# A change to a kernel

A Trainium2 kernel in raw Bass. Each change is traced through the code before it is run; then its result is given, and at the end why.

## The inputs

The reference program's inputs, by name, type and shape:

~~~text
x: float32 [6250, 256]
src: int32 [200000]
dst: int32 [200000]
edge_weight: float32 [200000]
L0_gnn_weight: float32 [256, 256]
L0_gnn_bias: float32 [256]
L0_mix_Wq: float32 [256, 256]
L0_mix_bq: float32 [256]
L0_mix_Wk: float32 [256, 256]
L0_mix_bk: float32 [256]
L0_mix_Wv: float32 [256, 256]
L0_mix_bv: float32 [256]
L0_mix_Wo: float32 [256, 256]
L0_mix_bo: float32 [256]
L0_mix_W1: float32 [256, 1024]
L0_mix_b1: float32 [1024]
L0_mix_W2: float32 [1024, 256]
L0_mix_b2: float32 [256]
L0_mix_ln1_g: float32 [256]
L0_mix_ln1_b: float32 [256]
L0_mix_ln2_g: float32 [256]
L0_mix_ln2_b: float32 [256]
L0_ffn_gamma: float32 [256]
L0_ffn_beta: float32 [256]
L0_ffn_Wr: float32 [256, 8]
L0_ffn_br: float32 [8]
L0_ffn_W1: float32 [8, 256, 512]
L0_ffn_b1: float32 [8, 512]
L0_ffn_W2: float32 [8, 512, 256]
L0_ffn_b2: float32 [8, 256]
~~~

## The kernel

This version passes the check below. Parts that the changes do not touch are left out, as marked.

~~~python
import concourse.bass as bass
from concourse import mybir
from contextlib import ExitStack
F32 = mybir.dt.float32
BF16 = mybir.dt.bfloat16
F16 = mybir.dt.float16
F32R = mybir.dt.float32r
I32 = mybir.dt.int32
U32 = mybir.dt.uint32
ALU = mybir.AluOpType
ACT = mybir.ActivationFunctionType
AX = mybir.AxisListType.X
ds = bass.ds
P = 128
N = 6250
NE = 200000
D = 256
KC = D // P
NH = 8
DH = D // NH
FF = 1024
FC = FF // P
E = 8
H = 512
HC = H // P
EPS = 1e-5
NB = -(-N // P)
LASTN = N - (NB - 1) * P
GB = 4
FULL = NB // GB
assert NB == FULL * GB + 1
EDGE_COLS = NE // P
TAILE = NE - P * EDGE_COLS
JT = 7
CH = 8
STREAMS = 2
BATCH = JT * CH
NQ = -(-(EDGE_COLS + 1) // BATCH)
ECP = NQ * BATCH
PAIRS = NQ // 2
assert NQ == 2 * PAIRS and PAIRS == FULL + 2
NOWHERE = 60 * P
KEPT = 12
RUN = 16
KP = 104
NF = 6
RECW = 8
assert (JT * P + NB * (RUN - 1)) // RUN <= KP
DUP = JT
MROWS = NB + DUP
assert MROWS == 56
ROOM = STREAMS * (RUN - 1)
HALF = 8
UNITS = HALF // 2
NG = (NE + NB * (ROOM + P - 1)) // P
STEPS_G = -(-NG // HALF)
NG = STEPS_G * HALF
ROWS = 4
HOTS = 3
AHEAD_HOT = HOTS - 1
AHEAD_LOW = AHEAD_HOT + 1
WIN = 8
NWIN = -(-STEPS_G // WIN)
NPART = 4
WT = WIN * HALF
NSLOT = NG * P
assert NG % NPART == 0 and NG // NPART <= 512
ZERO_DMAS = 14
assert NSLOT * RECW % (P * ZERO_DMAS) == 0
ZW0 = NSLOT * RECW // (P * ZERO_DMAS)
DUMP = 2048
assert KP * RUN <= DUMP
KV_LAST = (NB - 1) * 5 // 6
BEGIN = KV_LAST + 2
EVERY = 12
LOADED = BEGIN + FULL * EVERY + 12
assert BEGIN + FULL * EVERY + 16 < STEPS_G
def kv_step(b):
    return b * 5 // 6
def kv_at(s):
    return [b for b in range(NB) if kv_step(b) == s]
def local(g, s):
    return s - (BEGIN + g * EVERY)
TOPK = 2
PT = 2 * P
CAP = NB * P + PT
NPAIR = (TOPK * NB * P + E * (PT - 1)) // PT
ZW = D + E + 4
TOK = D + E
RING = 5
AHEAD = RING - 1
STEP = 4
LEAD = 3
STEPS = FULL + 1 - LEAD
LAST = STEPS * STEP
ZB = 3
assert TOPK * GB * P == STEP * PT
assert TOPK * GB * P * (STEPS + LEAD - 1) - E * (PT - 1) > PT * (LAST - 1)
assert LAST < NPAIR <= P
def wait(eng, sem, value, passed=None):
    eng.wait_ge(sem, value)
def wait_apart(eng, sem, value, passed):
    eng.wait_ge(sem, value)
    eng.sem_inc(passed, 1)
class Chain:
    def __init__(self, eng, sem, passed=None):
        self.eng, self.sem, self.base, self.off, self.k, self.passed = eng, sem, 0, 0, 0, passed
    def __call__(self, ins, apart=False):
        self.k += 1
        ins.then_inc(self.sem, 1)
        (wait_apart if apart else wait)(self.eng, self.sem, self.off + (self.base + self.k), self.passed)
    def turn(self, i, per):
        self.base, self.off, self.k = self.base + self.k, i * per, 0
    def end_turn(self, per):
        assert self.k == per, (self.k, per)
    def after(self, turns, per):
        self.base, self.off, self.k = self.base + turns * per, 0, 0
# ... lines 118 to 128 left out
def over_sort(eng, chain, per, body):
    half = KEPT // 2
    body(0, GB, GB, 2)
    over_turns(eng, chain, 1, half - 1, per, lambda i: body(i, GB, GB, 2))
    body(half - 1, GB, GB, 1)
    over_turns(eng, chain, half, FULL - 1, per, lambda i: body(i, GB, GB, 0))
    body(FULL - 1, GB, 1, 0)
    body(FULL, 1, 0, 0)
    body(FULL + 1, 0, 0, 0)
SORT_SEQ = 36
def program(nc, x, src, dst, edge_weight, gnn_w, gnn_b, Wq, bq, Wk, bk, Wv, bv, Wo, bo,
            W1, b1, W2, b2, ln1_g, ln1_b, ln2_g, ln2_b, gamma, beta, Wr, br, eW1, eb1, eW2, eb2, out):
    support = nc.dram_tensor("support", (NB * P, D), F32).ap()
    slots = nc.dram_tensor("slots", (NSLOT + STREAMS * DUMP, RECW), BF16).ap()
    xnb = nc.dram_tensor("xnb", (NB * P, D), F32).ap()
    resid = nc.dram_tensor("resid", (NB * P, D), F32).ap()
    routed = nc.dram_tensor("routed", (E * CAP + PT, ZW), F32).ap()
    total = nc.dram_tensor("total", (NB * P + PT, D), F32).ap()
    ctx = ExitStack()
    with ctx:
        def sem(name):
            return ctx.enter_context(nc.semaphore(name))
        def alloc(stack, name, shape, dt=F32):
            return stack.enter_context(nc.sbuf_tensor(name, shape, dt))
# ... lines 153 to 157 left out
        ps = [ctx.enter_context(nc.psum_tensor(f"ps{i}", [P, 512], F32)) for i in range(8)]
# ... lines 159 to 188 left out
        before = alloc(sorting, "before", [P, JT, JT, CH], BF16)
# ... lines 190 to 259 left out
        R = alloc(early, "R", [P, NB + 1, D])
# ... lines 261 to 433 left out
        MIXW_DMAS = 18
        LATE_DMAS = 4
        SCAT_ALL = NQ * CH // STREAMS * 16
        STORES = 16 * (FULL + 1)
        EARLY = (3, 4, 6, 7)
        LATER = (5, 0, 1, 2)
        def flagged(q, k, kept):
            if kept:
                return flags[:, ds(q, 1), :].rearrange("p a (j b c) -> p (a j) b c", b=NB, c=CH)
            return onehot[k][:, :, :, :]
        def blocks(g):
            return GB if g < FULL else 1
        def stores_before(g, k):
            return 16 * len(range(k, g + 1, 3))
        def sends_before(g, k):
            return sum(16 * TOPK * blocks(n) for n in range(k, g + 1, ZB))
        def needed(k):
            return k + LEAD - 1 if k < STEPS else FULL
        block = ctx.enter_context(nc.Block())
        @block.sync
        def _(sp):
            split = P * EDGE_COLS
            sp.wait_ge(e_ready, 1)
            for buf, a in ((eb[:, :].bitcast(I32), src), (ea[:, :].bitcast(I32), dst), (ec[:, :], edge_weight)):
                sp.dma_start(buf[:, 0:EDGE_COLS], a[0:split].rearrange("(p j) -> p j", p=P)).then_inc(edges_in, 16)
                with nc.allow_non_contiguous_dma(reason="the edges left over, one a partition"):
                    sp.dma_start(buf[0:TAILE, EDGE_COLS:EDGE_COLS + 1], a[split:NE].rearrange("(p j) -> p j", j=1)).then_inc(edges_in, 16)
            def load_x(to, g, nb, done):
                if nb == GB:
                    sp.dma_start(to[:, :, :], x[ds(g * (GB * P), GB * P), :].rearrange("(t p) d -> p t d", p=P)).then_inc(done, 16)
                else:
                    sp.dma_start(to[0:LASTN, 0, :], x[FULL * GB * P:N, :]).then_inc(done, 16)
            load_x(xin, 0, GB, x_in)
# ... lines 467 to 490 left out
            def load_slots(w):
                n = min(WT, NG - w * WT)
                if w >= 2:
                    sp.wait_ge(conv_done, w - 1)
                sp.dma_start(raws[w % 2][:, 0:n, :], table[:, w * WT:w * WT + n, :]).then_inc(raw_in[w % 2], 16)
# ... lines 496 to 502 left out
            def load_rows(to, a, g, done):
                row = g * (GB * P)
                sp.dma_start(to[:, 0:blocks(g), :], a[row:row + blocks(g) * P, :].rearrange("(t p) d -> p t d", p=P)).then_inc(done, 16)
            def load_expert(e):
                for n, (w, chunks) in enumerate(((eW1, KC), (eW2, HC))):
                    sp.dma_start(w_all[:, e, n, :].rearrange("p (c n) -> p c n", c=chunks),
                                 w[e, :, :].rearrange("(c p) n -> p c n", p=P)).then_inc(weights_in, 16)
# ... lines 510 to 523 left out
            def store_resid(g):
                row = g * (GB * P)
                sp.wait_ge(mix_done, g + 1)
                sp.dma_start(resid[row:row + blocks(g) * P, :].rearrange("(t p) d -> p t d", p=P),
                             fin[:, 0:blocks(g), :]).then_inc(resid_stored, 16)
# ... lines 529 to 552 left out
            store_resid(FULL)
            def store_v(g):
                row = g * (GB * P)
                sp.wait_ge(v_done, g + 1)
                sp.dma_start(total[row:row + blocks(g) * P, :].rearrange("(t p) d -> p t d", p=P),
                             y[g % 3][:, 0:blocks(g), :]).then_inc(v_stored[g % 3], 16)
            def load_xb(g):
                if g <= FULL:
                    load_rows(xb[g % 2], xnb, g, xb_in[g % 2])
            def load_y(g):
                if g <= FULL:
                    sp.wait_ge(z_done, g - 2)
                    sp.wait_ge(v_stored[g % 3], stores_before(g - 3, g % 3))
                    load_rows(y[g % 3], resid, g, y_in[g % 3])
            store_v(0)
            load_xb(2)
            sp.wait_ge(resid_stored, STORES)
            sp.wait_ge(carried, NG)
            for e in LATER:
                load_expert(e)
            sp.dma_start(b2_b[:, :, :].rearrange("p e n -> p (e n)"), eb2.rearrange("e n -> (e n)").partition_broadcast(P)).then_inc(bias_in, 16)
            for g in range(1, LEAD + 1):
                store_v(g)
                load_xb(g + 2)
                load_y(g + 2)
            def load_pair(i):
                if i % STEP == 0 and i <= LAST:
                    sp.wait_ge(map_done, i // STEP + 1)
                    for k in range(ZB):
                        sp.wait_ge(z_sent[k], sends_before(needed(i // STEP), k))
                    if i == LAST:
                        sp.wait_ge(empty_in, 32)
                        sp.wait_ge(tail_sent, 16 * E)
                if i >= RING:
                    sp.wait_ge(y_added, 32 * (i - RING + 1))
                row = sp.value_load(row_i[0:1, i:i + 1], min_val=0, max_val=E * CAP)
                sp.dma_start(zt[i % RING][:, :, :], routed[ds(row, PT), :].rearrange("(t p) c -> p t c", p=P)).then_inc(zt_in[i % RING], 16)
            for i in range(AHEAD):
                load_pair(i)
            for i in range(NPAIR):
                k, j = i // STEP, i % STEP
                if i + AHEAD < NPAIR:
                    load_pair(i + AHEAD)
                if k + LEAD < FULL and j == 1:
                    store_v(k + LEAD + 1)
                    load_xb(k + LEAD + 3)
                if k + LEAD < FULL and j == 3:
                    load_y(k + LEAD + 3)
            sp.wait_ge(y_added, 32 * NPAIR)
            sp.dma_start(out, total[0:N, :]).then_inc(out_stored, 16)
            sp.wait_ge(out_stored, 16)
        @block.gpsimd
        def _(pool):
            seq = Chain(pool, pool_seq)
            pool.memset(zeros[:, :], 0.0).then_inc(z_ready, 1)
            pool.memset(ones_bf[:, :], 1.0)
            seq(pool.memset(ones[:, :], 1.0))
            seq(pool.memset(blank[:, :, :], 0.0))
            pool.iota(blank[:, :, 1], [[1, ZW0 // RECW]], base=0, channel_multiplier=0,
# ... lines 612 to 651 left out
            def pair(i, nb, nxt, kept):
                for k in range(2):
                    scatter(i * 2 + k, k)
# ... lines 655 to 681 left out
            pool.sem_inc(const_l, 1)
            pool.dma_start(routed[E * CAP:E * CAP + PT, :].rearrange("(t p) c -> p t c", p=P), empty[:, :, :]).then_inc(empty_in, 16)
            pool.dma_start(total[NB * P:NB * P + PT, :].rearrange("(p t) d -> p t d", t=2), empty[:, :, 0:D]).then_inc(empty_in, 16)
            def send(g, first, last):
                pool.wait_ge(place_done, g + 1)
                for n in range(first, min(last, TOPK * blocks(g))):
                    j, m = n // TOPK, n % TOPK
                    pool.indirect_dma_start(
                        out=routed, out_offset=bass.IndirectOffsetOnAxis(ap=pos_r[g % ZB][:, m, j:j + 1], axis=0),
                        in_=zx[g % ZB][:, j, :], in_offset=None).then_inc(z_sent[g % ZB], 16)
            def send_tails(first, last):
                pool.wait_ge(tail_done, 1)
                for e in range(first, last):
                    pool.indirect_dma_start(
                        out=routed, out_offset=bass.IndirectOffsetOnAxis(ap=tail_i[:, e:e + 1], axis=0),
                        in_=empty[:, :, :].rearrange("p t c -> p (t c)"), in_offset=None).then_inc(tail_sent, 16)
            def add_pair(i):
                if i % STEP == 0 and i <= LAST:
                    for k in range(3):
                        pool.wait_ge(v_stored[k], stores_before(needed(i // STEP), k))
                if i == 0:
                    pool.wait_ge(empty_in, 32)
                if i:
                    pool.wait_ge(y_added, 32 * i)
                pool.wait_ge(y_done, i + 1)
                for t in range(2):
                    pool.indirect_dma_start(
                        out=total, out_offset=bass.IndirectOffsetOnAxis(ap=zt[i % RING][:, t, TOK:TOK + 1].bitcast(I32), axis=0),
                        in_=y_w[i % 2][:, t, :], in_offset=None, compute_op=ALU.add).then_inc(y_added, 16)
            for g in range(LEAD):
                send(g, 0, TOPK * GB)
            for i in range(NPAIR):
                k, j = i // STEP, i % STEP
                if k < STEPS and j < 2:
                    send(k + LEAD, 4 * j, 4 * j + 4)
                if k == STEPS - 1 and j < 2:
                    send_tails(4 * j, 4 * j + 4)
                add_pair(i)
        @block.tensor
        def _(pe):
            pe.wait_ge(consts, 1)
            pe.wait_ge(z_ready, 1)
            counts = ps[7][:, 0:NB * CH]
            pe.matmul(counts, lhsT=zeros[:, 0:P], rhs=zeros[:, 0:NB * CH], start=True, stop=False)
            def flat(q, k, j, kept):
                return flagged(q, k, kept)[:, j, :, :].rearrange("p b c -> p (b c)")
            def add_counts(i, kept):
                for k in range(2):
                    pe.wait_ge(oh_done, i * 2 + (k + 1))
                    for j in range(JT):
                        last = pe.matmul(counts, lhsT=ones_bf[:, :], rhs=flat(i * 2 + k, k, j, kept), start=False, stop=False, skip_group_check=True)
                    last.then_inc(oh_read, 1)
# ... lines 734 to 739 left out
            def transposes(nb, source, banks, done):
                for c in range(KC):
                    for j in range(nb):
                        last = pe.transpose(ps[banks[c]][:, j * P:(j + 1) * P], source[:, j, c * P:(c + 1) * P], ident[:, :])
                last.then_inc(done, 1)
            def ranks(q, k, kept):
                if not kept:
                    pe.wait_ge(oh_done, q + (NQ + 1 - KEPT))
                if not (isinstance(q, int) and q == 0):
                    pe.wait_ge(t1v_done, q)
                for j in range(JT):
                    pe.matmul(ps[0][:, 0:NB * CH], lhsT=ones_bf[:, :], rhs=flat(q, k, j, kept), start=(j == 0), stop=(j == JT - 1))
                for j in range(JT):
                    last = pe.matmul(ps[1][:, 0:NB * CH], lhsT=tri_bf[:, :], rhs=flat(q, k, j, kept), start=(j == 0), stop=(j == JT - 1))
                last.then_inc(oh_read, 1)
# ... lines 755 to 765 left out
            def products(i, j):
                if j == 0:
                    pe.wait_ge(trc_done, i + 1)
                if j >= 2 or not (isinstance(i, int) and i == 0):
                    pe.wait_ge(sup_read, i * GB + (j - 1))
                for c in range(KC):
                    last = pe.matmul(ps[5 + j % 2][:, 0:D], lhsT=xnT1[:, c, j * P:(j + 1) * P], rhs=wg_sb[:, c, :],
                                     start=(c == 0), stop=(c == KC - 1))
                last.then_inc(sup_done, 1)
            def turn(i, nb):
                pe.wait_ge(xn_done, i + 1)
                if not (isinstance(i, int) and i == 0):
                    pe.wait_ge(trc_done, i)
                transposes(nb, xn1, (4, 7), tr_done)
                products(i, 0)
# ... lines 781 to 813 left out
            def turn_keys(g):
                pe.wait_ge(kxn_done, g + 1)
                if g:
                    pe.wait_ge(ktrc_done, g)
                transposes(blocks(g), xn, (4, 5), ktr_done)
            def key_value(b):
                g, j = b // GB, b % GB
                pe.wait_ge(ktrc_done, g + 1)
                if b:
                    pe.wait_ge(kraw_done, b)
                    pe.wait_ge(v_read, b)
                for c in range(KC):
                    last = pe.matmul(ps[6][:, :], lhsT=xnT[:, c, j * P:(j + 1) * P], rhs=wkv_sb[:, c, :],
                                     start=(c == 0), stop=(c == KC - 1))
                last.then_inc(kv_done, 1)
            def accumulate(b):
                n = P if b < NB - 1 else LASTN
                pe.wait_ge(kphi_done, b + 1)
                for c in range(KC):
                    last = pe.matmul(ps[7][:, c * (P + 4):c * (P + 4) + P + 1], lhsT=kphi[0:n, b % 2, c * P:(c + 1) * P],
                                     rhs=vaug[0:n, b % 2, c, 0:P + 1], start=False, stop=False, skip_group_check=True)
                last.then_inc(acc_done, 1)
            def query(n, nb):
                T = nb * P
                pe.wait_ge(trc2_done, n + 1)
                for hh in range(KC):
                    for c in range(KC):
                        last = pe.matmul(ps[4 + hh][:, 0:T], lhsT=wq_sb[:, c, hh * P:(hh + 1) * P], rhs=xnT[:, c, 0:T],
                                         start=(c == 0), stop=(c == KC - 1))
                last.then_inc(q_done, 1)
            def attention(n, nb, prev):
                T = nb * P
# ... lines 846 to 854 left out
            def projected(n, nb):
                pe.wait_ge(attn_done, n + 1)
                for j in range(nb):
                    for c in range(KC):
                        last = pe.matmul(ps[4 + j // 2][:, (j % 2) * D:(j % 2 + 1) * D], lhsT=attnT[:, c, j * P:(j + 1) * P],
                                         rhs=wo_sb[:, c, :], start=(c == 0), stop=(c == KC - 1))
                last.then_inc(wo_done, 1)
            def hidden(n, nb, chunks):
                T = nb * P
# ... lines 864 to 872 left out
            def contracted(n, j, nb):
                if j == 0:
                    pe.wait_ge(relu_done, n * FC + FC)
                for f in range(FC):
                    last = pe.matmul(ps[6 + j // 2][:, (j % 2) * D:(j % 2 + 1) * D], lhsT=uT[:, f, j * P:(j + 1) * P],
                                     rhs=w2_sb[:, f, :], start=(f == 0), stop=(f == FC - 1))
                if j == nb - 1:
                    last.then_inc(ff2_done, 1)
            pe.matmul(ps[7][:, 0:2 * (P + 4)], lhsT=ones[:, :], rhs=nought[:, 0:2 * (P + 4)], start=True, stop=False)
            turn_keys(0)
            for s in range(STEPS_G):
# ... lines 884 to 894 left out
                for g in range(FULL + 1):
# ... lines 896 to 904 left out
                    if l == -1:
                        pe.wait_ge(xn2_done, g + 1)
                        if g:
                            pe.wait_ge(relu_done, g * FC)
                        else:
                            pe.wait_ge(ktrc_done, FULL + 1)
                        transposes(nb, xn, (4, 5), tr2_done)
# ... lines 912 to 917 left out
                    if l == 8:
                        pe.wait_ge(h1_done, g + 1)
                        transposes(nb, h1, (6, 7), trh_done)
            def turned(g, nb):
                pe.wait_ge(z_done, g + 1)
                for c in range(KC):
                    for j in range(nb):
                        last = pe.transpose(ps[4 + c][:, j * P:(j + 1) * P], zx[g % ZB][:, j, c * P:(c + 1) * P], ident[:, :])
                last.then_inc(zt_done, 1)
            def routes(g, nb):
                pe.wait_ge(ztc_done, g + 1)
                for j in range(nb):
                    for c in range(KC):
                        last = pe.matmul(ps[6][:, j * E:(j + 1) * E], lhsT=zT[:, c, j * P:(j + 1) * P], rhs=router_f[:, c, :],
                                         start=(c == 0), stop=(c == KC - 1))
                last.then_inc(logit_done, 1)
            def ranked(g, nb):
                pe.wait_ge(mask_done, g + 1)
                row = either[:, 0:nb, :].rearrange("p t e -> p (t e)")
                pe.matmul(ps[7][:, 0:nb * E], lhsT=tri_l[:, :], rhs=row, start=True, stop=True)
                pe.matmul(ps[7][:, GB * E:(GB + nb) * E], lhsT=ones[:, :], rhs=row, start=True, stop=True).then_inc(rank_done, 1)
            pe.wait_ge(late_in, 16 * LATE_DMAS)
            pe.wait_ge(const_l, 1)
            turned(0, GB)
            routes(0, GB)
            turned(1, GB)
            ranked(0, GB)
            routes(1, GB)
            ranked(1, GB)
            turned(2, GB)
            routes(2, GB)
            ranked(2, GB)
            turned(3, GB)
            routes(3, GB)
            def tz(i):
                pe.wait_ge(zt_in[i % RING], 16 * (i // RING + 1))
                pe.wait_ge(ztt_done, i)
                for c in range(KC):
                    for t in range(2):
                        last = pe.transpose(ps[0][:, c * PT + t * P:c * PT + (t + 1) * P], zt[i % RING][:, t, c * P:(c + 1) * P], ident[:, :])
                last.then_inc(tz_done, 1)
            def up(i):
                q = i % 2
                if i % STEP == 0 and i <= LAST:
                    pe.wait_ge(map_done, i // STEP + 1)
                e = pe.value_load(expert_i[0:1, i:i + 1], min_val=0, max_val=E - 1)
                pe.wait_ge(w1_done, i + 1)
                pe.wait_ge(ztt_done, i + 1)
                for half in range(2):
                    if i:
                        pe.wait_ge(gelu_done, (i - 1) * 2 + half + 1)
                    for f in range(2 * half, 2 * half + 2):
                        for c in range(KC):
                            last = pe.matmul(ps[1 + half][:, f % 2 * PT:(f % 2 + 1) * PT],
                                             lhsT=w1_sel[q][:, c * H + f * P:c * H + (f + 1) * P],
                                             rhs=zt_t[q][:, c, :], start=(c == 0), stop=(c == KC - 1))
                    last.then_inc(up_done, 1)
                return e
            def down(i, e):
                q = i % 2
                pe.wait_ge(gelu_done, i * 2 + 2)
                pe.wait_ge(y_done, i)
                for t in range(2):
                    for f in range(HC):
                        last = pe.matmul(ps[3][:, t * D:(t + 1) * D], lhsT=h_t[q][:, f, t * P:(t + 1) * P],
                                         rhs=w_all[:, ds(e, 1), 1, f * D:(f + 1) * D].rearrange("p e n -> p (e n)"),
                                         start=(f == 0), stop=(f == HC - 1))
                last.then_inc(down_done, 1)
            pe.wait_ge(weights_in, 32 * E)
            tz(0)
            for i in range(NPAIR + 1):
                k, j, n = i // STEP, i % STEP, i // STEP + LEAD
                if i < NPAIR:
                    e = up(i)
                if j == 3 and n < FULL:
                    turned(n + 1, blocks(n + 1))
                if i + 1 < NPAIR:
                    tz(i + 1)
                if i:
                    down(i - 1, before_e)
                if j == 3 and n < FULL:
                    routes(n + 1, blocks(n + 1))
                if k < STEPS and j == 0:
                    ranked(n, blocks(n))
                before_e = e
        @block.scalar
        def _(act):
            act.wait_ge(z_ready, 2)
            for k in range(ZERO_DMAS):
                act.dma_start(slots[0:NSLOT, :].rearrange("(p a t) c -> a p (t c)", p=P, a=ZERO_DMAS)[k, :, :],
                              blank[:, :, :].rearrange("p t c -> p (t c)")).then_inc(slots_zero, 16)
            def copy_transposed(n, nb, banks, wait, to, done):
                T = nb * P
                act.wait_ge(wait, n + 1)
                for c in range(KC):
                    last = act.activation(to[:, c, 0:T], ps[banks[c]][:, 0:T], ACT.Copy)
                last.then_inc(done, 1)
            def pack(q, k):
                for half in range(2):
                    act.wait_ge(sorted_, q * 2 + (half + 1))
                    if half == 0 and not (isinstance(q, int) and q < 2):
                        for s in range(STREAMS):
                            act.wait_ge(scattered[s], q * (16 * CH // STREAMS) - 16 * CH // STREAMS)
                    act.activation(rec[k][0:KP, half * (CH // 2):(half + 1) * (CH // 2), :, 0:NF],
                                   ps[2 + half][0:KP, 0:CH // 2 * RUN * NF].rearrange("p (c r f) -> p c r f", r=RUN, f=NF),
                                   ACT.Copy).then_inc(rec_done, 1)
            def count(q):
                act.wait_ge(oh_read, q + (NQ + 1))
                if not (isinstance(q, int) and q == 0):
                    act.wait_ge(t1v_done, q)
                act.activation(nrun[:, :, 1:NB + 1], ps[0][:, 0:NB * CH].rearrange("p (b c) -> p c b", c=CH), ACT.Copy,
                               bias=float(RUN - 1)).then_inc(counted, 1)
            def take(i, j, nb):
                act.wait_ge(sup_done, i * GB + (j + 1))
                if j == 0 and not (isinstance(i, int) and i == 0):
                    act.wait_ge(sup_stored, i * 16)
                act.activation(sup_sb[:, j, :], ps[5 + j % 2][:, 0:D], ACT.Copy).then_inc(sup_read, 1)
                if j == nb - 1:
                    act.wait_ge(sup_read, i * GB + nb)
                    act.dma_start(support[ds(i * (GB * P), nb * P), :].rearrange("(t p) d -> p t d", p=P),
                                  sup_sb[:, 0:nb, :]).then_inc(sup_stored, 16)
            def deviate(i, nb):
                act.wait_ge(var_done, i + 1)
                act.activation(frs[:, 0:nb], fmv[:, 0:nb, 1], ACT.Sqrt, bias=eps_col[:, 0:1]).then_inc(std_done, 1)
            def normalise(i, nb):
                act.wait_ge(scale_done, i + 1)
                if not (isinstance(i, int) and i == 0):
                    act.wait_ge(tr_done, i)
                for j in range(nb):
                    last = act.activation(xn1[:, j, :], xin[:, j, :], ACT.Identity, bias=shift1[:, j:j + 1], scale=frs[:, j:j + 1])
                last.then_inc(xn_done, 1)
# ... lines 1049 to 1082 left out
            def keys(b):
                if b >= 2:
                    act.wait_ge(acc_done, b - 1)
                act.wait_ge(kraw_done, b + 1)
                act.activation(vaug[:, b % 2, :, 0:P], ps[6][:, D:2 * D].rearrange("p (c e) -> p c e", c=KC), ACT.Copy).then_inc(v_read, 1)
                act.activation(kneg[:, b % 2, :], kraw[:, b % 2, :], ACT.Exp)
                act.activation(krelu[:, b % 2, :], kraw[:, b % 2, :], ACT.Relu).then_inc(kexp_done, 1)
# ... lines 1090 to 1120 left out
            def turned(g):
                T = blocks(g) * P
                act.wait_ge(zt_done, g + 1)
                for c in range(KC):
                    last = act.activation(zT[:, c, 0:T], ps[4 + c][:, 0:T], ACT.Copy)
                last.then_inc(ztc_done, 1)
            def deviation(g):
                nb = blocks(g)
                act.wait_ge(var_t, g + 1)
                act.activation(lrs[:, g % 2, 0:nb], lrs[:, g % 2, 0:nb], ACT.Sqrt).then_inc(std_t, 1)
            def odds(g):
                nb = blocks(g)
                act.wait_ge(gap_done, g + 1)
                act.activation(gw[:, 0:nb, 1], gw[:, 0:nb, 0], ACT.Exp).then_inc(exp_done, 1)
            deviation(0)
            deviation(1)
            turned(0)
            turned(1)
            odds(0)
            deviation(2)
            odds(1)
            turned(2)
            deviation(3)
            odds(2)
            turned(3)
            def z_turned(i):
                q = i % 2
                act.wait_ge(tz_done, i + 1)
                if i >= 2:
                    act.wait_ge(up_done, (i - 1) * 2)
                act.activation(zt_t[q][:, :, :].rearrange("p c n -> p (c n)"), ps[0][:, :], ACT.Copy).then_inc(ztt_done, 1)
            def gelu(i):
                q = i % 2
                act.wait_ge(picked, i + 1)
                if i >= 2:
                    act.wait_ge(down_done, i - 1)
                for half in range(2):
                    act.wait_ge(up_done, i * 2 + half + 1)
                    for f in range(2 * half, 2 * half + 2):
                        last = act.activation(h_t[q][:, f, :], ps[1 + half][:, f % 2 * PT:(f % 2 + 1) * PT], ACT.Gelu,
                                              bias=b1_sel[q][:, f:f + 1])
                    last.then_inc(gelu_done, 1)
            def take_up(i):
                q = i % 2
                if i % STEP == 0 and i <= LAST:
                    act.wait_ge(map_done, i // STEP + 1)
                e = act.value_load(expert_i[0:1, i:i + 1], min_val=0, max_val=E - 1)
                if i >= 2:
                    act.wait_ge(up_done, (i - 1) * 2)
                act.activation(w1_sel[q][:, :], w_all[:, ds(e, 1), 0, :].rearrange("p e n -> p (e n)"), ACT.Copy).then_inc(w1_done, 1)
            act.wait_ge(weights_in, 32 * E)
            take_up(0)
            z_turned(0)
            for i in range(NPAIR):
                k, j, n = i // STEP, i % STEP, i // STEP + LEAD
                if i + 1 < NPAIR:
                    take_up(i + 1)
                gelu(i)
                if j == 3 and n < FULL:
                    turned(n + 1)
                if i + 1 < NPAIR:
                    z_turned(i + 1)
                if k < STEPS and j == 0:
                    odds(n)
                if j == 2 and n < FULL:
                    deviation(n + 1)
        @block.vector
        def _(dve):
            seq = Chain(dve, dve_seq, dve_passed)
            srci, dsti, shifted = [e[:, :].bitcast(I32) for e in (eb, ea, ed)]
            dve.memset(srci[:, EDGE_COLS:ECP], NOWHERE)
            dve.memset(dsti[:, EDGE_COLS:ECP], 0)
            dve.memset(ec[:, EDGE_COLS:ECP], 0.0).then_inc(e_ready, 1)
            dve.memset(eps_col[:, :], EPS)
            dve.wait_ge(edges_in, 16 * 6)
# ... lines 1196 to 1199 left out
            def flag(q, k, n, kept=False):
                if not kept:
                    dve.wait_ge(oh_read, n - 1)
                dve.tensor_tensor(out=flagged(q, k, kept),
                                  in0=bkt[:, ds(q * BATCH, BATCH)].rearrange("p (j c) -> p j c", c=CH)[:, :, None, :].to_broadcast([P, JT, NB, CH]),
                                  in1=iota_b[:, None, :, :].to_broadcast([P, JT, NB, CH]), op=ALU.is_equal).then_inc(oh_done, 1)
# ... lines 1206 to 1233 left out
            def bcast3(a, shape):
                return a.to_broadcast(shape)
            def locate(q, k):
                cnt = ps[0][:, 0:NB * CH].rearrange("p (b c) -> p c b", c=CH)
# ... lines 1238 to 1290 left out
            def moments(source, nb, m, done):
                for j in range(nb):
                    last = dve.bn_stats(out=stats[:, j, :], in_=source[:, j, :])
                seq(last, apart=True)
                for j in range(nb):
                    last = dve.bn_aggr(out=m[:, j, :], in_=stats[:, j, :])
                last.then_inc(done, 1)
            def normalise(i, nb):
                dve.wait_ge(std_done, i + 1)
                seq(dve.reciprocal(out=frs[:, 0:nb], in_=frs[:, 0:nb]))
                dve.tensor_copy(out=mv[:, ds(i * GB, nb), :], in_=fmv[:, 0:nb, :])
                dve.tensor_copy(out=rstd[:, ds(i * GB, nb)], in_=frs[:, 0:nb])
                dve.scalar_tensor_tensor(out=shift1[:, 0:nb], in0=fmv[:, 0:nb, 0], scalar=-1.0, in1=frs[:, 0:nb],
                                         op0=ALU.mult, op1=ALU.mult).then_inc(scale_done, 1)
# ... lines 1305 to 1336 left out
            def wide(row, nb):
                return row_b[:, row:row + 1, :].to_broadcast([P, nb, D])
# ... lines 1339 to 1350 left out
            def select(s):
                a, h = s // WIN % 2, s % 2
                if s >= 2:
                    dve.wait_ge(hot_done, s - 1)
                col = s % WIN * HALF
                dve.tensor_tensor(out=is_low[h][:, :, :], in0=iota_x[:, :, :],
                                  in1=t_low[a][:, None, col:col + HALF].to_broadcast([P, P, HALF]), op=ALU.is_equal).then_inc(is_low_done, 1)
# ... lines 1358 to 1368 left out
            def widen_keys(g):
                dve.wait_ge(xa_in, g * 16 + 16)
                if g:
                    dve.wait_ge(ktr_done, g)
                for j in range(blocks(g)):
                    b = g * GB + j
                    last = dve.tensor_scalar(out=xn[:, j, :], in0=xa[:, j, :], scalar1=mv[:, b, 0:1], scalar2=rstd[:, b:b + 1],
                                             op0=ALU.subtract, op1=ALU.mult)
                last.then_inc(kxn_done, 1)
            def keys(b):
                dve.wait_ge(kv_done, b + 1)
                dve.tensor_tensor(out=kraw[:, b % 2, :], in0=ps[6][:, 0:D], in1=bkv_b[:, 0:D], op=ALU.add).then_inc(kraw_done, 1)
            def phi(b):
                dve.wait_ge(kexp_done, b + 1)
                if b >= 2:
                    dve.wait_ge(acc_done, b - 1)
                dve.scalar_tensor_tensor(out=kphi[:, b % 2, :], in0=kneg[:, b % 2, :], scalar=1.0, in1=krelu[:, b % 2, :],
                                         op0=ALU.min, op1=ALU.add).then_inc(kphi_done, 1)
# ... lines 1387 to 1399 left out
            def queries(n, nb):
                T = nb * P
# ... lines 1402 to 1412 left out
            def weigh_heads(n, nb, step):
                T = nb * P
# ... lines 1415 to 1425 left out
            def add_halves(nb, to, base, banks):
                for q in range(-(-nb // 2)):
                    w = min(2, nb - 2 * q)
                    last = dve.tensor_tensor(out=to[:, 2 * q:2 * q + w, :], in0=base[:, 2 * q:2 * q + w, :],
                                             in1=ps[banks + q][:, 0:w * D].rearrange("p (t d) -> p t d", d=D), op=ALU.add)
                return last
# ... lines 1432 to 1442 left out
            def finish(g, nb):
                seq(layer_norm(g, nb, fin, fmv, frs, std2_done, (4, 5), fin))
                dve.wait_ge(xf_in, g * 16 + 16)
                dve.tensor_tensor(out=fin[:, 0:nb, :], in0=fin[:, 0:nb, :], in1=xf[:, 0:nb, :], op=ALU.add).then_inc(mix_done, 1)
# ... lines 1447 to 1465 left out
            for s in range(STEPS_G):
# ... lines 1467 to 1478 left out
                for g in range(FULL + 1):
# ... lines 1480 to 1504 left out
                    if l == 9:
                        dve.wait_ge(trh_done, g + 1)
                        dve.tensor_tensor(out=h1[:, 0:nb, :], in0=h1[:, 0:nb, :], in1=wide(1, nb), op=ALU.add)
            def read(g):
                k, nb = g % 3, blocks(g)
                dve.wait_ge(xb_in[g % 2], 16 * (g // 2 + 1))
                dve.wait_ge(y_in[k], 16 * (g // 3 + 1))
                base = xb[g % 2]
                seq(dve.tensor_tensor(out=base[:, 0:nb, :], in0=R[:, g * GB:g * GB + nb, :], in1=base[:, 0:nb, :], op=ALU.add))
                dve.scalar_tensor_tensor(out=y[k][:, 0:nb, :], in0=base[:, 0:nb, :], scalar=0.0, in1=y[k][:, 0:nb, :],
                                         op0=ALU.max, op1=ALU.add).then_inc(v_done, 1)
            def spread_of(g):
                k, nb = g % 3, blocks(g)
                wait_apart(dve, v_done, g + 1, dve_passed)
                for j in range(nb):
                    last = dve.bn_stats(out=lstats[:, j, :], in_=y[k][:, j, :])
                seq(last, apart=True)
                for j in range(nb):
                    last = dve.bn_aggr(out=lmv[:, g % 2, j, :], in_=lstats[:, j, :])
                seq(last)
                dve.tensor_scalar(out=lrs[:, g % 2, 0:nb], in0=lmv[:, g % 2, 0:nb, 1], scalar1=1.0 + EPS, scalar2=EPS * EPS,
                                  op0=ALU.mult, op1=ALU.add).then_inc(var_t, 1)
            def norm(g):
                nb = blocks(g)
                k, z = g % 2, zx[g % ZB]
                dve.wait_ge(std_t, g + 1)
                seq(dve.reciprocal(out=lrs[:, k, 0:nb], in_=lrs[:, k, 0:nb]))
                if g >= ZB:
                    dve.wait_ge(z_sent[g % ZB], sends_before(g - ZB, g % ZB))
                for j in range(nb):
                    last = dve.scalar_tensor_tensor(out=z[:, j, 0:D], in0=y[g % 3][:, j, :], scalar=lmv[:, k, j, 0:1],
                                                    in1=lrow_b[:, 0, :], op0=ALU.subtract, op1=ALU.mult)
                seq(last)
                for j in range(nb):
                    last = dve.scalar_tensor_tensor(out=z[:, j, 0:D], in0=z[:, j, 0:D], scalar=lrs[:, k, j:j + 1],
                                                    in1=lrow_b[:, 1, :], op0=ALU.mult, op1=ALU.add)
                last.then_inc(z_done, 1)
            def prefer(n):
                nb = blocks(n)
                dve.wait_ge(logit_done, n + 1)
                seq(dve.tensor_tensor(out=logit[:, 0:nb, :], in0=ps[6][:, 0:nb * E].rearrange("p (t e) -> p t e", e=E),
                                      in1=br_b[:, None, :].to_broadcast([P, nb, E]), op=ALU.add), apart=True)
                for j in range(nb):
                    last = dve.max(out=top[:, j, :], in_=logit[:, j, :])
                seq(last, apart=True)
                for j in range(nb):
                    last = dve.max_index(out=topi[:, j, :], in_max=top[:, j, :], in_values=logit[:, j, :])
                seq(last)
                dve.tensor_tensor(out=gw[:, 0:nb, 0], in0=top[:, 0:nb, 1], in1=top[:, 0:nb, 0], op=ALU.subtract).then_inc(gap_done, 1)
            def mark(n):
                nb = blocks(n)
                seq(dve.tensor_copy(out=topf[:, 0:nb, :], in_=topi[:, 0:nb, 0:TOPK]))
                for m in range(TOPK):
                    last = dve.tensor_tensor(out=chosen[:, m, 0:nb, :], in0=iota_row[:, None, 0:E].to_broadcast([P, nb, E]),
                                             in1=topf[:, 0:nb, m:m + 1].to_broadcast([P, nb, E]), op=ALU.is_equal)
                seq(last)
                dve.tensor_tensor(out=either[:, 0:nb, :], in0=chosen[:, 0, 0:nb, :], in1=chosen[:, 1, 0:nb, :],
                                  op=ALU.add).then_inc(mask_done, 1)
            def weigh_shares(n):
                z, nb = zx[n % ZB], blocks(n)
                dve.wait_ge(exp_done, n + 1)
                seq(dve.tensor_scalar(out=gw[:, 0:nb, 2], in0=gw[:, 0:nb, 1], scalar1=1.0, scalar2=None, op0=ALU.add))
                seq(dve.reciprocal(out=gw[:, 0:nb, 2], in_=gw[:, 0:nb, 2]))
                seq(dve.tensor_tensor(out=gw[:, 0:nb, 3], in0=gw[:, 0:nb, 1], in1=gw[:, 0:nb, 2], op=ALU.mult))
                for m in range(TOPK):
                    last = dve.tensor_tensor(out=share[:, m, 0:nb, :], in0=chosen[:, m, 0:nb, :],
                                             in1=gw[:, 0:nb, 2 + m:3 + m].to_broadcast([P, nb, E]), op=ALU.mult)
                seq(last)
                dve.tensor_tensor(out=z[:, 0:nb, D:D + E], in0=share[:, 0, 0:nb, :], in1=share[:, 1, 0:nb, :], op=ALU.add)
                dve.tensor_copy(out=z[:, 0:nb, TOK].bitcast(I32), in_=tok_all[:, n * GB:n * GB + nb])
            def settle(n):
                nb = blocks(n)
                dve.wait_ge(rank_done, n + 1)
                for j in range(nb):
                    seq(dve.tensor_tensor(out=run[:, j + 1, :], in0=run[:, j, :], in1=ps[7][:, (GB + j) * E:(GB + j + 1) * E], op=ALU.add))
                seq(dve.tensor_tensor(out=rowpos[:, 0:nb, :], in0=ps[7][:, 0:nb * E].rearrange("p (t e) -> p t e", e=E),
                                      in1=run[:, 0:nb, :], op=ALU.add))
                dve.tensor_copy(out=run[:, 0, :], in_=run[:, nb, :])
                for m in range(TOPK):
                    last = dve.tensor_tensor(out=pick[:, m, 0:nb, :], in0=chosen[:, m, 0:nb, :], in1=rowpos[:, 0:nb, :], op=ALU.mult)
                seq(last)
                seq(dve.tensor_reduce(out=posf[:, :, 0:nb], in_=pick[:, :, 0:nb, :], axis=mybir.AxisListType.X, op=ALU.add))
                dve.tensor_copy(out=pos_r[n % ZB][:, :, 0:nb], in_=posf[:, :, 0:nb]).then_inc(place_done, 1)
            def list_pairs(first, last):
                n, partial = last - first, last == NPAIR
                seq(dve.tensor_tensor(out=filled_i[:, :], in0=run[:, 0, :], in1=first_row[:, :], op=ALU.subtract))
                if partial:
                    seq(dve.tensor_scalar(out=filled_i[:, :], in0=filled_i[:, :], scalar1=float(PT - 1), scalar2=None, op0=ALU.add))
                seq(dve.tensor_scalar(out=filled_i[:, :], in0=filled_i[:, :], scalar1=PT.bit_length() - 1, scalar2=None,
                                      op0=ALU.logical_shift_right))
                seq(dve.tensor_tensor_scan(out=ends[:, :], data0=ones[:, 0:E], data1=filled_i[:, :], initial=0.0, op0=ALU.mult, op1=ALU.add))
                seq(dve.tensor_tensor(out=ends[:, :], in0=ends[:, :], in1=taken[:, :], op=ALU.subtract))
                dve.scalar_tensor_tensor(out=taken[:, :], in0=ends[:, :], scalar=float(STEP), in1=taken[:, :], op0=ALU.min, op1=ALU.add)
                seq(dve.tensor_tensor(out=start[:, :], in0=filled_i[:, :], in1=ends[:, :], op=ALU.subtract))
                seq(dve.scalar_tensor_tensor(out=start[:, :], in0=start[:, :], scalar=float(PT), in1=first_row[:, :], op0=ALU.mult, op1=ALU.add))
                dve.tensor_tensor(out=leap[:, 0:E - 1], in0=start[:, 1:E], in1=start[:, 0:E - 1], op=ALU.subtract)
                seq(dve.tensor_tensor(out=past[:, 0:n, :], in0=iota_row[:, 0:n, None].to_broadcast([P, n, E]),
                                      in1=ends[:, None, :].to_broadcast([P, n, E]), op=ALU.is_ge))
                seq(dve.tensor_reduce(out=count_e[:, 0:n], in_=past[:, 0:n, :], axis=AX, op=ALU.add))
                seq(dve.tensor_tensor(out=past[:, 0:n, :], in0=past[:, 0:n, :], in1=leap[:, None, :].to_broadcast([P, n, E]), op=ALU.mult))
                seq(dve.tensor_reduce(out=hops[:, 0:n], in_=past[:, 0:n, :], axis=AX, op=ALU.add))
                seq(dve.scalar_tensor_tensor(out=hops[:, 0:n], in0=hops[:, 0:n], scalar=start[:, 0:1], in1=step_row[:, 0:n],
                                             op0=ALU.add, op1=ALU.add))
                dve.tensor_scalar(out=row_i[:, first:last], in0=hops[:, 0:n], scalar1=float(E * CAP), scalar2=None, op0=ALU.min)
                dve.tensor_scalar(out=expert_i[:, first:last], in0=count_e[:, 0:n], scalar1=float(E - 1), scalar2=None,
                                  op0=ALU.min).then_inc(map_done, 1)
            def mark_tails():
                seq(dve.tensor_scalar(out=tail_f[:, :], in0=run[:, 0, :], scalar1=part_col[:, 0:1], scalar2=None, op0=ALU.add))
                dve.tensor_copy(out=tail_i[:, :], in_=tail_f[:, :]).then_inc(tail_done, 1)
            read(0)
            spread_of(0)
            read(1)
            spread_of(1)
            dve.wait_ge(const_l, 1)
            dve.tensor_scalar(out=step_row[:, :], in0=iota_row[:, 0:NPAIR - LAST], scalar1=float(PT), scalar2=None, op0=ALU.mult)
            dve.memset(taken[:, :], 0.0)
            dve.memset(leap[:, E - 1:E], float(E * CAP))
# ... lines 1622 to 1624 left out
            dve.wait_ge(late_in, 16 * LATE_DMAS)
            norm(0)
            norm(1)
            prefer(0)
            mark(0)
            read(2)
            spread_of(2)
            weigh_shares(0)
            settle(0)
            prefer(1)
            mark(1)
            norm(2)
            weigh_shares(1)
            settle(1)
            read(3)
            spread_of(3)
            prefer(2)
            mark(2)
            weigh_shares(2)
            settle(2)
            list_pairs(0, STEP)
            norm(3)
            prefer(3)
            mark(3)
            def choose(i):
                q = i % 2
                if i % STEP == 0 and i <= LAST:
                    dve.wait_ge(map_done, i // STEP + 1)
                e = dve.value_load(expert_i[0:1, i:i + 1], min_val=0, max_val=E - 1)
                if i >= 2:
                    dve.wait_ge(gelu_done, i * 2 - 2)
                dve.tensor_copy(out=b1_sel[q][:, :], in_=b1_cols[:, ds(e, 1), :].rearrange("p e f -> p (e f)")).then_inc(picked, 1)
                return e
            def weigh(i, e):
                q = i % 2
                dve.wait_ge(down_done, i + 1)
                if i >= 2:
                    dve.wait_ge(y_added, 32 * (i - 1))
                seq(dve.tensor_tensor(out=y_w[q][:, :, :], in0=ps[3][:, :].rearrange("p (t d) -> p t d", d=D),
                                      in1=b2_b[:, ds(e, 1), :].to_broadcast([P, 2, D]), op=ALU.add))
                for t in range(2):
                    last = dve.tensor_scalar(out=y_w[q][:, t, :], in0=y_w[q][:, t, :], scalar1=zt[i % RING][:, t, D:D + E][:, ds(e, 1)],
                                             scalar2=None, op0=ALU.mult)
                last.then_inc(y_done, 1)
            dve.wait_ge(bias_in, 16)
            dve.wait_ge(cols_in, 16 * E)
            e = choose(0)
            for i in range(NPAIR):
                k, j, n = i // STEP, i % STEP, i // STEP + LEAD
                following = choose(i + 1) if i + 1 < NPAIR else None
                if k < STEPS and j == 0:
                    weigh_shares(n)
                    settle(n)
                    if n == FULL:
                        mark_tails()
                    list_pairs((k + 1) * STEP, (k + 2) * STEP if k + 1 < STEPS else NPAIR)
                if j == 1 and n < FULL:
                    read(n + 1)
                    spread_of(n + 1)
                if j == 2 and n < FULL:
                    norm(n + 1)
                if j == 3 and n < FULL:
                    prefer(n + 1)
                    mark(n + 1)
                weigh(i, e)
                e = following
_OUT = ("out", (N, D))
_NAMES = ["x", "src", "dst", "edge_weight", "L0_gnn_weight", "L0_gnn_bias", "L0_mix_Wq", "L0_mix_bq", "L0_mix_Wk",
          "L0_mix_bk", "L0_mix_Wv", "L0_mix_bv", "L0_mix_Wo", "L0_mix_bo", "L0_mix_W1", "L0_mix_b1", "L0_mix_W2",
          "L0_mix_b2", "L0_mix_ln1_g", "L0_mix_ln1_b", "L0_mix_ln2_g", "L0_mix_ln2_b", "L0_ffn_gamma", "L0_ffn_beta",
          "L0_ffn_Wr", "L0_ffn_br", "L0_ffn_W1", "L0_ffn_b1", "L0_ffn_W2", "L0_ffn_b2"]
def kernel(**inputs):
    import numpy as np
    import concourse.bacc as bacc
    from concourse.bass_utils import run_bass_kernel_spmd
    nc = bacc.Bacc("TRN2", target_bir_lowering=False, num_devices=1)
    arrays, args = {}, []
    for name in _NAMES:
        a = np.ascontiguousarray(inputs[name])
        arrays["in_" + name] = a
        args.append(nc.dram_tensor("in_" + name, a.shape, mybir.dt.from_np(a.dtype), kind="ExternalInput").ap())
    out = nc.dram_tensor(_OUT[0], _OUT[1], F32, kind="ExternalOutput").ap()
    program(nc, *args, out)
    result = run_bass_kernel_spmd(nc, [arrays], core_ids=[0])
    return result.results[0][_OUT[0]]
~~~

## The check

Each version is built for the chip and then run in the instruction-level simulator with its race detector on. The run must end, and the outputs must be finite and agree with the reference within bounds. A version can fail by a data race, a semaphore race, a deadlock, NaN or inf, wrong values, a read of memory that it has not written, or a refusal by the build. The simulator fills memory that was never written with NaN and refuses most reads of bytes that still belong to an earlier tile.

## Change 1, to the kernel above

~~~diff
--- before.py
+++ after.py
@@ -90,12 +90,12 @@
 RING = 5
 AHEAD = RING - 1
 STEP = 4
-LEAD = 3
-STEPS = FULL + 1 - LEAD
+LEAD = 4
+STEPS = FULL + 2 - LEAD
 LAST = STEPS * STEP
 ZB = 3
 assert TOPK * GB * P == STEP * PT
-assert TOPK * GB * P * (STEPS + LEAD - 1) - E * (PT - 1) > PT * (LAST - 1)
+assert TOPK * GB * P * (STEPS + LEAD - 2) - E * (PT - 1) > PT * (LAST - 1)
 assert LAST < NPAIR <= P
 def wait(eng, sem, value, passed=None):
     eng.wait_ge(sem, value)
@@ -448,7 +448,7 @@
         def sends_before(g, k):
             return sum(16 * TOPK * blocks(n) for n in range(k, g + 1, ZB))
         def needed(k):
-            return k + LEAD - 1 if k < STEPS else FULL
+            return k + LEAD - 2 if k < STEPS else FULL
         block = ctx.enter_context(nc.Block())
         @block.sync
         def _(sp):
@@ -593,10 +593,9 @@
                 k, j = i // STEP, i % STEP
                 if i + AHEAD < NPAIR:
                     load_pair(i + AHEAD)
-                if k + LEAD < FULL and j == 1:
+                if k + LEAD < FULL and j == 2:
                     store_v(k + LEAD + 1)
                     load_xb(k + LEAD + 3)
-                if k + LEAD < FULL and j == 3:
                     load_y(k + LEAD + 3)
             sp.wait_ge(y_added, 32 * NPAIR)
             sp.dma_start(out, total[0:N, :]).then_inc(out_stored, 16)
@@ -712,8 +711,8 @@
                 send(g, 0, TOPK * GB)
             for i in range(NPAIR):
                 k, j = i // STEP, i % STEP
-                if k < STEPS and j < 2:
-                    send(k + LEAD, 4 * j, 4 * j + 4)
+                if 0 < k < STEPS and j < 2:
+                    send(k + LEAD - 1, 4 * j, 4 * j + 4)
                 if k == STEPS - 1 and j < 2:
                     send_tails(4 * j, 4 * j + 4)
                 add_pair(i)
@@ -989,15 +988,17 @@
                 k, j, n = i // STEP, i % STEP, i // STEP + LEAD
                 if i < NPAIR:
                     e = up(i)
-                if j == 3 and n < FULL:
-                    turned(n + 1, blocks(n + 1))
                 if i + 1 < NPAIR:
                     tz(i + 1)
+                if j == 2 and n <= FULL:
+                    routes(n, blocks(n))
                 if i:
                     down(i - 1, before_e)
-                if j == 3 and n < FULL:
-                    routes(n + 1, blocks(n + 1))
-                if k < STEPS and j == 0:
+                if i == 0:
+                    ranked(LEAD - 1, GB)
+                if j == 1 and n <= FULL:
+                    turned(n, blocks(n))
+                if j == 3 and n <= FULL:
                     ranked(n, blocks(n))
                 before_e = e
         @block.scalar
@@ -1171,16 +1172,19 @@
             act.wait_ge(weights_in, 32 * E)
             take_up(0)
             z_turned(0)
+            odds(3)
             for i in range(NPAIR):
                 k, j, n = i // STEP, i % STEP, i // STEP + LEAD
                 if i + 1 < NPAIR:
                     take_up(i + 1)
                 gelu(i)
-                if j == 3 and n < FULL:
-                    turned(n + 1)
+                if i == 0:
+                    deviation(LEAD)
                 if i + 1 < NPAIR:
                     z_turned(i + 1)
-                if k < STEPS and j == 0:
+                if j == 1 and n <= FULL:
+                    turned(n)
+                if j == 3 and n <= FULL:
                     odds(n)
                 if j == 2 and n < FULL:
                     deviation(n + 1)
@@ -1669,23 +1673,28 @@
             dve.wait_ge(bias_in, 16)
             dve.wait_ge(cols_in, 16 * E)
             e = choose(0)
+            weigh_shares(3)
+            settle(3)
+            list_pairs(STEP, 2 * STEP)
+            read(LEAD)
+            spread_of(LEAD)
             for i in range(NPAIR):
                 k, j, n = i // STEP, i % STEP, i // STEP + LEAD
                 following = choose(i + 1) if i + 1 < NPAIR else None
-                if k < STEPS and j == 0:
+                if j == 0 and n <= FULL:
+                    norm(n)
+                if j == 1 and n < FULL:
+                    read(n + 1)
+                    spread_of(n + 1)
+                if j == 2 and n <= FULL:
+                    prefer(n)
+                    mark(n)
+                if j == 3 and n <= FULL:
                     weigh_shares(n)
                     settle(n)
                     if n == FULL:
                         mark_tails()
-                    list_pairs((k + 1) * STEP, (k + 2) * STEP if k + 1 < STEPS else NPAIR)
-                if j == 1 and n < FULL:
-                    read(n + 1)
-                    spread_of(n + 1)
-                if j == 2 and n < FULL:
-                    norm(n + 1)
-                if j == 3 and n < FULL:
-                    prefer(n + 1)
-                    mark(n + 1)
+                    list_pairs((k + 2) * STEP, (k + 3) * STEP if k + 2 < STEPS else NPAIR)
                 weigh(i, e)
                 e = following
 _OUT = ("out", (N, D))
~~~

### Trace

**Step 1. The diff, hunk by hunk.**
- Constants: `LEAD` 3→4 and `STEPS = FULL + 2 - LEAD`. With NB=49 and FULL=12, STEPS stays 10, LAST stays 40 and NPAIR=(12544+2040)//256=56. The capacity assert subtracts 2 in place of 1.
- `needed(k)`: `k + LEAD - 2`.
- SP loop: `store_v`, `load_xb` and `load_y` all sit at j==2. The SP prologue `for g in range(1, LEAD + 1)` has no edited line, but its bound follows LEAD.
- Pool: `send(k + LEAD - 1, ...)` for k>0. Its prologue `range(LEAD)` now runs to group 3.
- PE: `ranked(3)` at i==0, `turned(n)` at j==1, `routes(n)` at j==2, `ranked(n)` at j==3 (banks 4 and 5, 6, 7).
- ACT: `odds(3)` after `z_turned(0)`, `deviation(4)` at i==0, `turned(n)` at j==1, `odds(n)` at j==3.
- DVE: after `choose(0)` come `weigh_shares(3)`, `settle(3)`, `list_pairs(4, 8)`, `read(4)`, `spread_of(4)`. The loop has norm at j==0, read at j==1, prefer and mark at j==2, settle and list_pairs at j==3.

**Step 2. Asserts.** New: 1024·(10+4−2) − 2040 = 10248, against 256·39 = 9984, so it holds. `LAST < NPAIR <= P` is 40 < 56 <= 128. The list_pairs ranges are (0,4) and (4,8) before the loop, then k=0 gives (8,12), k=7 gives (36,40), and k=8 (n=12) gives (40, NPAIR). The eleven calls cover all pairs. `step_row` has NPAIR−LAST=16 columns, as the last call needs.

**Step 3. `needed`.** The old value is k+2, the new value is k+4−2 = k+2, and both are 12 from k=10. The waits in `load_pair` and `add_pair` keep their values.

**Step 4. SP prologue with LEAD=4.** The order is `store_v(0)`, `load_xb(2)`, the resid and weight waits, then g=1,2,3,4 of
`store_v(g); load_xb(g + 2); load_y(g + 2)`,
and only after that `for i in range(AHEAD): load_pair(i)`.
The fourth trip is new. `store_v(4)` opens with `sp.wait_ge(v_done, g + 1)`, that is v_done >= 5. So `load_pair(0)` now stands behind v_done = 5. Question: can the fifth v_done arrive without any pair loaded?

**Step 5. Who raises v_done to 5.** The increment is in `read`, at `.then_inc(v_done, 1)`. In DVE order, read(0), read(1), read(2) and read(3) precede `list_pairs(0, STEP)`, giving 4. The fifth is `read(LEAD)`, which stands after
`e = choose(0)`, `weigh_shares(3)`, `settle(3)`, `list_pairs(STEP, 2 * STEP)`.
`wait_apart(dve, v_done, ...)` increments `dve_passed`, not v_done. The DVE stream reaches read(4) only by passing every wait in those calls.

`choose(0)` needs map_done >= 1, which `list_pairs(0, STEP)` supplies, so it passes. `weigh_shares(3)` begins with `dve.wait_ge(exp_done, n + 1)`, that is exp_done >= 4.

**Step 6. Who raises exp_done to 4.** `odds(g)` does. ACT's prologue has odds(0), odds(1) and odds(2), so 3. The fourth is the added `odds(3)`, placed as
`act.wait_ge(weights_in, 32 * E); take_up(0); z_turned(0); odds(3)`.
`take_up(0)` needs map_done >= 1, which is there, and its up_done wait is skipped at i<2. `z_turned(0)` begins `act.wait_ge(tz_done, i + 1)`: tz_done >= 1. ACT cannot issue odds(3) until that wait passes.

**Step 7. Who raises tz_done to 1.** PE `tz(0)`, whose first line is `pe.wait_ge(zt_in[i % RING], 16 * (i // RING + 1))`: zt_in[0] >= 16. The only increment of zt_in shown is the DMA in `load_pair`, and slot 0 is first filled by `load_pair(0)`, which SP issues after `store_v(4)`.

The chain closes:
- SP waits v_done >= 5 before `load_pair(0)`;
- DVE waits exp_done >= 4 before `read(4)`;
- ACT waits tz_done >= 1 before `odds(3)`;
- PE waits zt_in[0] >= 16 before raising tz_done.

Each wait is met only by an instruction behind the next one on another engine. This is a cycle with no alternative incrementer.

**Step 8. A second knot on the same path.** Even if exp_done came, `settle(3)` waits `rank_done >= 4`. The prologue ranks 0, 1 and 2. `ranked(LEAD - 1, GB)` stands in PE's iteration 0 after `up(0)`, which waits `ztt_done >= 1`, again from `z_turned(0)`. So the cycle closes through PE also.

Did the old order avoid it? There the last prologue store was `store_v(3)`, needing v_done 4, and read(3) precedes every pair-dependent wait. `weigh_shares(3)` stood inside the loop with no SP pair load behind it. The cycle is therefore new.

**Step 9. Left-out lines.** DVE lines 1622 to 1624 lie between the `leap` memset and the late_in wait, before `norm(0)`. `read(4)` there would duplicate the printed one, and nothing printed relies on it. The other omissions lie outside these prologues. The cycle rests on printed lines.

**Step 10. Anything earlier than the hang.** `load_xb(5)` at g=3 overwrites xb[1] after v_done >= 4, so after read(3). `load_y(5)` waits z_done >= 3 and v_stored for group 2, so y[2] is free. Pool's `send(3)` waits place_done >= 4, behind `settle(3)`, and simply joins the stalled set. PE's prologue up to `routes(3)` is untouched. No unordered access shows before the stall.

**Step 11. Steady state, for completeness.** `norm(4)` needs std_t 5, from `deviation(4)` after `gelu(0)`; gelu(0) needs picked 1 and up_done 2, neither behind norm(4). `load_pair(8)` at SP i=4 needs map_done 3, from list_pairs at DVE i=3, and group 4's sends, which Pool issues at i=4 after add_pair(3). SP at j==2 calls `store_v(k+5)`, whose read is at DVE j==1. These orders close on the printed waits, but they are never reached.

**Step 12. Weighing.** The cycle of steps 4 to 8 does not depend on timing: SP must complete the wait in `store_v(4)` before any pair load, and DVE's `read(4)` needs work on the first loaded pair. It is certain on every schedule and comes before the reordered loop bodies. The forecast is that all engines stall in the prologue of the pair phase, so the run deadlocks.

Verdict before the run: it deadlocks (chance of passing: 2 in 100).

### Result

The version deadlocked.

~~~text
DeadlockException: Deadlock detected!
simulate(): machine quiescent with 19 timeline(s) still parked — deadlock:
  core 0 I-15265: parked on SemWait { wait: SyncWait { sync_type: semaphore, id: 242, ant_name: Some("zt_in0"), wait_mode: sem_ge_imm, wait_value: Some(16), wait_reg: None }, receive_overhead_ns: 12 }
  core 0 I-22315: parked on SemWait { wait: SyncWait { sync_type: semaphore, id: 204, ant_name: Some("tz_done"), wait_mode: sem_ge_imm, wait_value: Some(1), wait_reg: None }, receive_overhead_ns: 8 }
  core 0 I-317: parked on SemWait { wait: SyncWait { sync_type: semaphore, id: 181, ant_name: Some("v_done"), wait_mode: sem_ge_imm, wait_value: Some(5), wait_reg: None }, receive_overhead_ns: 0 }
  core 0 I-56393: parked on SemWait { wait: SyncWait { sync_type: semaphore, id: 189, ant_name: Some("exp_done"), wait_mode: sem_ge_imm, wait_value: Some(4), wait_reg: None }, receive_overhead_ns: 7 }
[cut]
~~~

## Trying a fix

Steps 4 to 7 found this. `I-317` is `store_v(4)` waiting for `v_done` 5; the `exp_done` 4, `tz_done` 1 and `zt_in0` 16 waits complete that cycle. The message is cut. The fourth trip must remain; here it goes behind the first four `load_pair` calls.

~~~diff
--- before.py
+++ after.py
@@ -572,5 +572,5 @@
                 load_expert(e)
             sp.dma_start(b2_b[:, :, :].rearrange("p e n -> p (e n)"), eb2.rearrange("e n -> (e n)").partition_broadcast(P)).then_inc(bias_in, 16)
-            for g in range(1, LEAD + 1):
+            for g in range(1, LEAD):
                 store_v(g)
                 load_xb(g + 2)
@@ -590,4 +590,7 @@
             for i in range(AHEAD):
                 load_pair(i)
+            store_v(LEAD)
+            load_xb(LEAD + 2)
+            load_y(LEAD + 2)
             for i in range(NPAIR):
                 k, j = i // STEP, i % STEP
~~~

The first four pair loads need `map_done` 1 and sends through group 2, all available before `read(4)`. Pairs 0 and 1 let PE reach `ranked(3)`, then DVE passes `settle(3)` and raises `v_done` to 5. The moved calls keep their `v_done`, `z_done` and `v_stored` waits, and finish before SP's loop needs group 4 stored. The remaining risk is the reordered steady state, never run before, where a semaphore race could appear; its printed waits close. Chance of passing: 86 in 100.

The patched version passed the check.

The run confirms that moving the fourth trip behind the first four pair loads breaks the ring; the patched version was not run on a chip. The patch cures the fault and keeps the change's reordering. It gives up only issuing group 4's store and group 6's loads ahead of those pair loads. No other place needs mending: `odds(3)` may stay after `z_turned(0)`, since `load_pair(0)` no longer waits for `read(4)`.

## Why change 1 failed

The rule is that an engine's wait cannot be met by an increment that depends, even through other engines, on work which that engine issues only after the wait. Before the change, the last prologue store needed only `read(3)`, which DVE issued ahead of every wait on a pair. A chip would hang as well, since the Trainium skill's hang page names unsatisfiable semaphore waits as a cause.

The trace in hindsight. The forecast of a deadlock was right, and steps 4 to 7 decided it. Step 8's second knot, rank_done 4 behind `up(0)`, follows from the code, though the printed part of the message does not show it; the patched version lacks it, because `load_pair(0)` no longer waits for v_done 5.

One phrase in step 8 is false: `weigh_shares(3)` in the old loop "with no SP pair load behind it". There `load_pair(4)` waited for map_done 2, which DVE raised after `settle(3)`; of the first five loads, only `load_pair(0)` to `load_pair(3)` were free of it. The conclusion stands.

Two details elsewhere are also inexact. Step 11 puts group 4's sends at Pool i=4 after `add_pair(3)`, but only four of the eight go there; the other four go at i=5, after `add_pair(4)`, and `load_pair(8)` waits for all eight. That order still closes. Step 4's "weight waits" on SP are waits on `resid_stored` and `carried`; SP starts weight loads there and does not wait for them.

The recounted figures 10248, 9984, 56 and eleven list calls hold. The patched version's pass supports step 11's claim that the loop's order closes.

To carry over. When a pipeline-depth constant is raised, recount every unedited loop bounded by it, and for each added trip follow every wait in it through the other engines to see whether the increment needs work that the same queue issues later.
